# A change to a kernel

A Trainium2 kernel in raw Bass. Each change is traced through the code before it is run; then its result is given, and at the end why.

## The inputs

From the reference program:

~~~python
kernel_name = 'mk_conv_preact_d2_conv_nchw256_d92bb9'
~~~

The reference program's inputs, by name, type and shape:

~~~text
x: float32 [4, 256, 80, 80]
L0_conv_w_off: float32 [18, 256, 3, 3]
L0_conv_w_deform: float32 [256, 256, 3, 3]
L1_conv_Wr: float32 [256, 4]
L1_conv_We: float32 [4, 256, 256]
L1_conv_Ws: float32 [1, 256, 256]
~~~

## The kernel

This version passes the check below. Parts that the changes do not touch are left out, as marked.

~~~python
from contextlib import ExitStack
import concourse.bass as bass
from concourse import mybir
F32 = mybir.dt.float32
BF16 = mybir.dt.bfloat16
I32 = mybir.dt.int32
U32 = mybir.dt.uint32
ALU = mybir.AluOpType
ACT = mybir.ActivationFunctionType
AX = mybir.AxisListType
P = 128
IMAGES, CH, SIDE = 4, 256, 80
HALVES = CH // P
TAPS = 9
PATCH = 16
STRIPS = SIDE // PATCH
COLS = SIDE // PATCH
TILES = 2
PIX = PATCH * PATCH
STRIP_PIX = PATCH * SIDE
STRIP_TILES = COLS * TILES
EXPERTS = 4
OFFS = 2 * TAPS
GROUP = 8
RIM = 2
WIDE = SIDE + 2 * RIM
# ... lines 27 to 39 stand in the diff
PREP = 15
STAGE = 3 * HALVES
EPS = 1e-5
START = 1
class Step:
    def __init__(self, b):
        self.sample = b if 0 <= b < IMAGES else None
        self.table = b + 1 if 0 <= b + 1 < IMAGES else None
        self.refill = b + 2 if b + 2 < IMAGES else None
        self.expert = b - 1 if 0 <= b - 1 < IMAGES else None
        self.only_refill = b == -2
# ... lines 51 to 59 stand in the diff
        if step.refill is not None:
            at[i, "x"] = n
            n += 1
        if step.sample is not None:
            at[i, "x1"] = n
            n += 1
    return at
GN_A, GN_B, GN_C = 4, 4, 3
GN_OPS = GN_A + GN_B + GN_C
def build(nc, x, w_offset, w_deform, w_router, w_expert, w_shared, ident, group_mean, position,
          strip_row, first_wins, sum_parts, out):
    chain_of = gn_chains()
    tables = [nc.dram_tensor(f"table{b}", [ENTRIES, 2 * CH], F32, kind="Internal") for b in range(IMAGES)]
    with ExitStack() as ctx:
        def sb(name, shape, dt=F32):
            return ctx.enter_context(nc.sbuf_tensor(name, shape, dt))
        def pb(name, shape):
            return ctx.enter_context(nc.psum_tensor(name, shape, F32))
        def sem(name):
            return ctx.enter_context(nc.semaphore(name))
        idn = sb("idn", [P, P])
        idn_bf = sb("idn_bf", [P, P], BF16)
        gmean = sb("gmean", [P, P])
        posc = sb("posc", [P, 2, STRIP_TILES * TAPS])
        srow = sb("srow", [P, STRIPS])
        order = sb("order", [P, TILES, EXPERTS])
        woff = sb("woff", [P, TAPS * HALVES, P // QUADS])
        pick = sb("pick", [P, OFFS])
        wdef = sb("wdef", [P, TAPS * HALVES, CH])
        wrt = sb("wrt", [P, HALVES, EXPERTS])
# ... lines 90 to 104 stand in the diff
        weight = [sb(f"weight{j}", [P, TILES, TAPS, 4]) for j in range(COLS)]
        corners = sb("corners", [P, RING, 4 * CH])
        val = sb("val", [P, 2, HALVES, PIX])
        x1 = sb("x1", [P, STRIP_RING, HALVES, PATCH, SIDE])
        stat_x1 = sb("stat_x1", [P, HALVES, STRIPS * COLS, 6])
        xn = sb("xn", [P, HALVES, PIX])
        xm = sb("xm", [P, 2, HALVES, PIX])
        top = sb("top", [P, TILES])
        score = sb("score", [P, TILES, EXPERTS])
        mask = sb("mask", [P, TILES, EXPERTS], BF16)
# ... lines 115 to 135 stand in the diff
        zeroed = sem("zeroed")
        consts_made = sem("consts_made")
        rim_out = sem("rim_out")
        x_in = [sem(f"x_in{i}") for i in range(STRIPS)]
        x_stats = sem("x_stats")
        gn_dve = sem("gn_dve")
        gn_sums = sem("gn_sums")
        gn_root = sem("gn_root")
        staged = sem("staged")
        part_done = sem("part_done")
        part_copied = sem("part_copied")
# ... lines 147 to 153 stand in the diff
        unit_free = sem("unit_free")
        unit_taken = sem("unit_taken")
        scaled = sem("scaled")
        blended = sem("blended")
        val_ready = sem("val_ready")
        conv_done = sem("conv_done")
        resid_in = sem("resid_in")
        x1_done = sem("x1_done")
        x1_stats = sem("x1_stats")
        xn_ready = sem("xn_ready")
        logits_done = sem("logits_done")
        routed = sem("routed")
        mask_done = sem("mask_done")
        xm_ready = sem("xm_ready")
        moe_done = sem("moe_done")
        out_ready = sem("out_ready")
        out_stored = sem("out_stored")
        ROUTE = 5
# ... lines 172 to 178 stand in the diff
        }
        def start(eng, name):
            for counter, unit in started[name]:
                eng.sem_inc(counter, START * unit)
        def reuse(n, l):
            return n if isinstance(l, int) and l == 0 else n - 1
        block = ctx.enter_context(nc.Block())
        @block.sync
        def _(sp):
            start(sp, "sync")
            sp.dma_start(idn[:, :], ident).then_inc(consts_in, 16)
            sp.dma_start(gmean[:, :], group_mean).then_inc(consts_in, 16)
# ... lines 191 to 201 left out
            def rims():
                zeros = strip[0:WIDE, 0, :, :].rearrange("p r c -> p (r c)")
                for t in tables:
                    last = ENTRIES - WIDE
# ... lines 206 to 209 left out
            def strip_body(step, s, last):
                if step.sample is not None:
                    q = STRIPS * step.sample + s
                    if step.expert is not None:
                        sp.wait_ge(out_stored, 16 * START + (q - STRIPS) * 16)
                    sp.dma_start(x1[:, bass.ds(q % STRIP_RING, 1), :, :, :].rearrange("p o h r c -> p (o h) (r c)"),
                                 x[step.sample, :, :, bass.ds(STRIP_PIX * s, STRIP_PIX)].rearrange("h p n -> p h n")
                                 ).then_inc(resid_in, 16)
                if last and step.refill is not None:
                    if step.table is not None:
                        sp.wait_ge(staged, STAGE * STRIPS * (step.table + 1))
                    for i in range(STRIPS):
                        if step.sample is not None:
                            sp.wait_ge(conv_done, START + PAIRS * (STRIPS * step.sample + s) + 2 * i + 1)
# ... lines 224 to 237 stand in the diff
                    sp.dma_start(out[step.expert, :, :, bass.ds(STRIP_PIX * s, STRIP_PIX)].rearrange("h p n -> p h n"),
# ... lines 239 to 245 stand in the diff
                    sp.dma_start(wexp[:, :, :], w_expert).then_inc(weights_in, 16)
                    sp.dma_start(xm[:, 0, :, :], w_shared).then_inc(weights_in, 16)
            sp.wait_ge(out_stored, 16 * START + 16 * STRIPS * IMAGES)
        @block.gpsimd
        def _(pool):
            nc.gpsimd.memset(strip[:, :, :, :], 0.0).then_inc(zeroed, 1)
# ... lines 252 to 258 left out
            def strip_body(step, s, last):
                q = STRIPS * step.sample + s
                for j in range(COLS):
                    g = COLS * q + j
                    tile = STRIP_TILES * s + TILES * j
                    nc.gpsimd.tensor_copy(entry[j][:, :, :], entry_img[:, bass.ds(tile, TILES), :]).then_inc(picked, 1)
                    nc.gpsimd.tensor_copy(weight[j][:, :, :, :].rearrange("p t k c -> p t (k c)"),
                                          weight_img[:, bass.ds(tile, TILES), :, :].rearrange("p t k c -> p t (k c)")
                                          ).then_inc(picked, 1)
                    pool.wait_ge(picked, 2 * (g + 1))
                    for v in range(UNITS // COLS):
                        k, t = divmod(v, TILES)
                        local = UNITS // COLS * j + v
                        pool.wait_ge(unit_free, UNITS * q + local + 1).then_inc(unit_taken, 1)
                        nc.gpsimd.indirect_dma_start(
                            corners[:, local % RING, :], None, tables[step.sample][:, :],
                            bass.IndirectOffsetOnAxis(ap=entry[j][:, t, k:k + 1], axis=0),
                        ).then_inc(gathered[local % RING], 16)
            for step in STEPS:
# ... lines 278 to 285 stand in the diff
            act.wait_ge(zeroed, ZEROED)
            def scale_corner(q, l):
                j, k = divmod(l % PAIRS, TAPS)
                for t in range(TILES):
                    local = TILES * (l % PAIRS) + t
                    act.wait_ge(gathered[local % RING], 16 * (UNITS // RING * (q + l // PAIRS) + local // RING + 1))
                    c = corners[:, local % RING, 0:CH]
                    nc.scalar.activation(c, c, ACT.Identity, bias=zero[:, 0:1],
                                         scale=weight[j][:, t, k, 0:1]).then_inc(scaled, 1)
# ... lines 295 to 301 left out
            def stage(s, piece, edge_row):
# ... lines 303 to 305 left out
                if piece == 0:
                    nc.scalar.activation(strip[:, h, 1:1 + PATCH, cols], xin[:, h, bass.ds(PATCH * s + 1, PATCH), :],
                                         ACT.Identity, bias=shift_x[:, h:h + 1], scale=sc).then_inc(staged, 1)
                elif piece == 1:
                    bias = zero[:, 0:1] if edge_row else shift_x[:, h:h + 1]
                    nc.scalar.activation(strip[:, h, 0:1, cols], xin[:, h, bass.ds(PATCH * s, 1), :],
                                         ACT.Identity, bias=bias, scale=sc).then_inc(staged, 1)
                else:
# ... lines 314 to 319 stand in the diff
            def strip_body(i, step, s, last):
                for j in range(COLS):
                    for k in range(TAPS):
                        l = TAPS * j + k
                        if step.sample is not None:
                            q = STRIPS * step.sample + s
                            if not (last and l + 3 >= PAIRS):
# ... lines 327 to 357 stand in the diff
                                    gn_take_root(chain_of[i, "x"])
                                if k == 8:
                                    act.wait_ge(gn_dve, GN_OPS * (chain_of[i, "x"] + 1))
                                    if step.table is not None:
                                        act.wait_ge(offs_done, STRIPS * (step.table + 1))
                                    else:
                                        act.wait_ge(rim_out, 16 * 4 * IMAGES)
                                    for piece in range(STAGE):
                                        stage(0, piece, True)
                            elif not last and step.table is not None and 2 <= k < 2 + STAGE:
# ... lines 368 to 378 stand in the diff
        def _(pe):
            start(pe, "tensor")
            pe.wait_ge(consts_in, 16 * CONSTS)
            def turn_pair(q, l):
                n = PAIRS * q + l
                l = l % PAIRS
                pe.wait_ge(val_ready, START + reuse(n, l))
                for t in range(TILES):
                    pe.wait_ge(blended, 6 * n + 5 + t)
                    unit = (TILES * l + t) % RING
                    for h in range(HALVES):
                        mm = nc.tensor.transpose(p_turn[l % 2][:, PIX * h + P * t:PIX * h + P * (t + 1)],
# ... lines 391 to 405 left out
            def offset_part(q, l):
                j, i = divmod(l, PART_SLOTS)
                g = COLS * q + j
                if i < PART_ROUNDS:
                    if i == 0:
                        pe.wait_ge(part_copied, START + g)
                    for kh in range(QUADS * i, min(QUADS * (i + 1), TAPS * HALVES)):
# ... lines 413 to 415 left out
                        mm = nc.tensor.matmul(p_part[c:c + P // QUADS, 0:PIX], woff[:, kh, :],
                                              strip[:, h, row:row + PATCH, col:col + PATCH],
                                              start=(i == 0), stop=(kh + QUADS >= TAPS * HALVES))
                    if i == PART_ROUNDS - 1:
                        mm.then_inc(part_done, 1)
                elif i == PART_ROUNDS + 1:
                    pe.wait_ge(part_copied, START + g + 1)
                    for t in range(TILES):
                        at = OFFS * (TILES * j + t)
                        mm = nc.tensor.matmul(p_offs[:, at:at + OFFS], part[:, P * t:P * (t + 1)], pick[:, :],
# ... lines 426 to 480 stand in the diff
                    pe.wait_ge(staged, STAGE * (q + 1))
                    pe.wait_ge(prepped, START + PREP * q)
                for j in range(COLS):
                    for k in range(TAPS):
                        l = TAPS * j + k
                        if step.sample is not None:
                            q = STRIPS * step.sample + s
                            if not (last and l + 1 >= PAIRS):
                                turn_pair(q, l + 1)
# ... lines 490 to 513 stand in the diff
            start(dve, "vector")
            dve.wait_ge(consts_in, 16 * CONSTS)
            nc.vector.tensor_copy(idn_bf[:, :], idn[:, :]).then_inc(consts_made, 1)
            def blend(q, l):
                n = PAIRS * q + l
# ... lines 519 to 531 left out
            def finish_patch(q, s, j):
                g = COLS * q + j
                dve.wait_ge(conv_done, START + TAPS * (g + 1))
                if j == 0:
                    dve.wait_ge(resid_in, 16 * (q + 1))
                at = x1[:, bass.ds(q % STRIP_RING, 1), :, :, PATCH * j:PATCH * (j + 1)].rearrange(
                    "p o h r c -> p (o h) r c")
                nc.vector.tensor_tensor(at, p_acc[j % 2][:, :].rearrange("p (h r c) -> p h r c", h=HALVES, c=PATCH),
                                        at, ALU.add).then_inc(x1_done, 1)
                dve.wait_ge(x1_done, START + g + 1)
                for h in range(HALVES):
                    nc.vector.bn_stats(stat_x1[:, h, bass.ds(COLS * s + j, 1), :],
                                       x1[:, bass.ds(q % STRIP_RING, 1), h, :, PATCH * j:PATCH * (j + 1)]
                                       .rearrange("p o r c -> p (o r) c")).then_inc(x1_stats, 1)
            def prepare(q, s, op):
# ... lines 547 to 552 left out
                if op == 0:
                    ins = nc.vector.scalar_tensor_tensor(out=pyx[:, 0, :], in0=posc[:, 0, :], scalar=srow[:, bass.ds(s, 1)],
                                                         in1=offs[:, 0, :], op0=ALU.add, op1=ALU.add)
                elif op == 1:
                    ins = nc.vector.tensor_tensor(pyx[:, 1, :], posc[:, 1, :], offs[:, 1, :], ALU.add)
                elif op == 2:
                    ins = nc.vector.tensor_scalar(pyx[:, :, :], pyx[:, :, :], float(-RIM), SIDE + 0.5, ALU.max, ALU.min)
                elif op == 3:
                    ins = nc.vector.tensor_copy(whole[:, :, :], pyx[:, :, :])
                elif op == 4:
                    ins = nc.vector.tensor_copy(floor[:, :, :], whole[:, :, :])
                elif op == 5:
                    ins = nc.vector.tensor_tensor(tmp[:, :, :], floor[:, :, :], pyx[:, :, :], ALU.is_gt)
                elif op == 6:
                    ins = nc.vector.tensor_tensor(floor[:, :, :], floor[:, :, :], tmp[:, :, :], ALU.subtract)
# ... lines 568 to 580 stand in the diff
                    wx = w_far if c // 2 else w_near
                    ins = nc.vector.tensor_tensor(weight_img[:, row, :, c].rearrange("p t k -> p (t k)"),
# ... lines 583 to 589 stand in the diff
                dve.wait_ge(routed, ROUTE * g + 1)
                nc.vector.tensor_tensor(score[:, :, :], logits, best, ALU.is_ge).then_inc(routed, 1)
                dve.wait_ge(routed, ROUTE * g + 2)
                nc.vector.tensor_tensor(score[:, :, :], score[:, :, :], order[:, :, :], ALU.mult).then_inc(routed, 1)
# ... lines 594 to 609 stand in the diff
                at = x1[:, bass.ds(q % STRIP_RING, 1), :, :, PATCH * j:PATCH * (j + 1)].rearrange(
                    "p o h r c -> p (o h) r c")
                nc.vector.tensor_tensor(at, p_moe[:, :].rearrange("p (h r c) -> p h r c", h=HALVES, c=PATCH),
                                        at, ALU.add).then_inc(out_ready, 1)
            def x_stat(image, n):
# ... lines 615 to 617 left out
                rows = STAT_PIX // SIDE
                at = 1 + PATCH * i + rows * c
                nc.vector.bn_stats(stat_x[:, h, STRIP_PIX // STAT_PIX * i + c, :],
                                   xin[:, h, at:at + rows, :].rearrange("p r c -> p (r c)")).then_inc(x_stats, 1)
            def gn_before(chain, stats):
                base = GN_OPS * chain
                for h in range(HALVES):
                    nc.vector.bn_aggr(mv[:, h, :], stats[:, h, :, :].rearrange("p n v -> p (n v)")).then_inc(gn_dve, 1)
                dve.wait_ge(gn_dve, base + 2)
                nc.vector.tensor_tensor(sq[:, :], mv[:, :, 0], mv[:, :, 0], ALU.mult).then_inc(gn_dve, 1)
                dve.wait_ge(gn_dve, base + 3)
                nc.vector.tensor_tensor(mv[:, :, 1], mv[:, :, 1], sq[:, :], ALU.add).then_inc(gn_dve, 1)
# ... lines 630 to 636 stand in the diff
                nc.vector.tensor_tensor(gvar[:, :], gmv[:, :, 1], gsq[:, :], ALU.subtract).then_inc(gn_dve, 1)
                dve.wait_ge(gn_dve, base + 3)
                nc.vector.tensor_scalar(gvar[:, :], gvar[:, :], EPS, None, ALU.add).then_inc(gn_dve, 1)
            def gn_after(chain, scale, shift, below):
                base = GN_OPS * chain + GN_A + GN_B
                dve.wait_ge(gn_root, chain + 1)
                nc.vector.reciprocal(scale[:, :], root[:, :]).then_inc(gn_dve, 1)
                dve.wait_ge(gn_dve, base + 1)
                nc.vector.scalar_tensor_tensor(out=shift[:, :], in0=gmv[:, :, 0], scalar=-1.0, in1=scale[:, :],
                                               op0=ALU.mult, op1=ALU.mult).then_inc(gn_dve, 1)
                dve.wait_ge(gn_dve, base + 2)
                if below:
                    nc.vector.tensor_copy(shift_below[:, 0:STRIPS - 1, :],
                                          shift[:, :].rearrange("p (o h) -> p o h", o=1)
# ... lines 651 to 660 stand in the diff
                            for op in range(2 * k, min(2 * k + 2, PREP)):
# ... lines 662 to 672 stand in the diff
                                for n in range(2 * (l - TAPS - 2), 2 * (l - TAPS - 2) + 2):
                                    x_stat(step.refill, n)
                            if l == TAPS * (COLS - 1) + 3:
                                dve.wait_ge(x_stats, HALVES * STAT_PIECES * (step.refill + 1))
                                gn_before(chain_of[i, "x"], stat_x)
                            if l == TAPS * (COLS - 1) + 5:
# ... lines 679 to 699 stand in the diff
                    gn_after(chain_of[i, "x1"], scale_x1, shift_x1, False)
def kernel(x, L0_conv_w_off, L0_conv_w_deform, L1_conv_Wr, L1_conv_We, L1_conv_Ws):
    import numpy as np
    import concourse.bacc as bacc
    from concourse.bass_utils import run_bass_kernel_spmd
    p = np.arange(P)
    tile = np.arange(STRIP_TILES)[None, :, None]
    tap = np.arange(TAPS)[None, None, :]
    py = (tile % TILES) * 8 + p[:, None, None] // PATCH + tap // 3 - 1
# ... lines 709 to 737 left out
~~~

## The check

Each version is built for the chip and then run in the instruction-level simulator with its race detector on. The run must end, and the outputs must be finite and agree with the reference within bounds. A version can fail by a data race, a semaphore race, a deadlock, NaN or inf, wrong values, a read of memory that it has not written, or a refusal by the build. The simulator fills memory that was never written with NaN and refuses most reads of bytes that still belong to an earlier tile.

## Change 1, to the kernel above

~~~diff
--- before.py
+++ after.py
@@ -27,13 +27,15 @@
 ENTRIES = (SIDE + 2 * RIM - 1) * WIDE
 TROW = 112
 TURNS = WIDE * PATCH // TROW
-CHUNK = 3
+CHUNK = 2
+CHUNKS = TURNS // CHUNK
 PAIRS = COLS * TAPS
 UNITS = PAIRS * TILES
 RING = 9
 STRIP_RING = STRIPS + 1
 QUADS = 4
 PART_ROUNDS = -(-TAPS * HALVES // QUADS)
+CHUNK_SLOTS = 6
 PART_SLOTS = PART_ROUNDS + 2
 STAT_PIX = 320
 STAT_PIECES = SIDE * SIDE // STAT_PIX
@@ -51,9 +53,10 @@
 STEPS = [Step(b) for b in range(-2, IMAGES + 1)]
 def each_strip(eng, step, body):
     if not step.only_refill:
-        with eng.Fori(0, STRIPS - 1) as s:
-            body(s, False)
-    body(STRIPS - 1, True)
+        body(0, True, False)
+        with eng.Fori(1, STRIPS - 1) as s:
+            body(s, False, False)
+    body(STRIPS - 1, False, True)
 def gn_chains():
     at, n = {}, 0
     for i, step in enumerate(STEPS):
@@ -90,15 +93,15 @@
         wexp = sb("wexp", [P, EXPERTS * HALVES, CH])
         xin = sb("xin", [P, HALVES, SIDE + 2, SIDE])
         strip = sb("strip", [P, HALVES, PATCH + 2, WIDE])
-        turned = sb("turned", [TROW, CHUNK, CH])
+        turned = sb("turned", [TROW, 2, CHUNK, CH])
         stat_x = sb("stat_x", [P, HALVES, STAT_PIECES, 6])
         part = sb("part", [P, PIX])
         pyx = sb("pyx", [P, 2, STRIP_TILES * TAPS])
         whole = sb("whole", [P, 2, STRIP_TILES * TAPS], I32)
         floor = sb("floor", [P, 2, STRIP_TILES * TAPS])
         tmp = whole[:, :, :].bitcast(F32)
-        w_far = sb("w_far", [P, 2, STRIP_TILES * TAPS])
-        w_near = pyx
+        w_far = pyx
+        w_near = floor
         entry_img = sb("entry_img", [P, STRIPS * STRIP_TILES, TAPS], U32)
         weight_img = sb("weight_img", [P, STRIPS * STRIP_TILES, TAPS, 4])
         entry = [sb(f"entry{j}", [P, TILES, TAPS], U32) for j in range(COLS)]
@@ -115,21 +118,21 @@
         mv = sb("mv", [P, HALVES, 2])
         sq = sb("sq", [P, HALVES])
         gmv = sb("gmv", [P, HALVES, 2])
-        gsq = sb("gsq", [P, HALVES])
+        gsq = sq
         gvar = sb("gvar", [P, HALVES])
-        root = sb("root", [P, HALVES])
-        scale_x = sb("scale_x", [P, HALVES])
-        shift_x = sb("shift_x", [P, HALVES])
+        root = gvar
+        affine = sb("affine", [P, 4, HALVES])
+        scale_x, shift_x, scale_x1, shift_x1 = (affine[:, n, :] for n in range(4))
         shift_below = sb("shift_below", [P, STRIPS, HALVES])
         zero = sb("zero", [P, 1])
-        scale_x1 = sb("scale_x1", [P, HALVES])
-        shift_x1 = sb("shift_x1", [P, HALVES])
         p_turn = [pb(f"p_turn{i}", [P, HALVES * PIX]) for i in range(2)]
         p_acc = [pb(f"p_acc{i}", [P, HALVES * PIX]) for i in range(2)]
         p_part = pb("p_part", [P, PIX + STRIP_TILES * OFFS])
         p_offs = p_part[:, PIX:PIX + STRIP_TILES * OFFS]
-        p_table = pb("p_table", [P, CH])
-        p_mask = pb("p_mask", [P, 2, PIX])
+        p_table = pb("p_table", [P, CHUNK, CH])
+        p_route = pb("p_route", [P, 512])
+        p_logits = p_route[:, 0:TILES * EXPERTS]
+        p_mask = p_route[:, P:512].bitcast(BF16).rearrange("p (e n) -> p e n", e=EXPERTS - 1)
         p_moe = pb("p_moe", [P, HALVES * PIX])
         consts_in = sem("consts_in")
         weights_in = sem("weights_in")
@@ -147,7 +150,7 @@
         offs_done = sem("offs_done")
         table_turned = sem("table_turned")
         table_copied = sem("table_copied")
-        table_out = sem("table_out")
+        table_out = [sem(f"table_out{i}") for i in range(2)]
         prepped = sem("prepped")
         picked = sem("picked")
         gathered = [sem(f"gathered{i}") for i in range(RING)]
@@ -172,7 +175,7 @@
         ZEROED = 6
         CONSTS = 8
         started = {
-            "sync": [(table_out, 16), (out_stored, 16)],
+            "sync": [(table_out[0], 16), (table_out[1], 16), (out_stored, 16)],
             "scalar": [(val_ready, 1), (part_copied, 1), (table_copied, 1)],
             "tensor": [(conv_done, 1), (mask_done, 1), (moe_done, 1)],
             "vector": [(x1_done, 1), (xm_ready, 1), (out_ready, 1), (prepped, 1)],
@@ -224,14 +227,14 @@
                         load_x(step.refill, i)
                 if step.table is not None:
                     t = tables[step.table]
-                    for c in range(TURNS // CHUNK):
-                        sp.wait_ge(table_copied, START + TURNS * (STRIPS * step.table + s) + CHUNK * (c + 1))
+                    for c in range(CHUNKS):
+                        sp.wait_ge(table_copied, START + CHUNKS * (STRIPS * step.table + s) + c + 1)
                         f = (PATCH * s + RIM) * WIDE + TROW * CHUNK * c
-                        src = turned[:, :, :]
+                        src = turned[:, c % 2, :, :]
                         sp.dma_start(t[bass.ds(f, TROW * CHUNK), 0:CH].rearrange("(i p) c -> p i c", p=TROW),
-                                     src).then_inc(table_out, 16)
+                                     src).then_inc(table_out[c % 2], 16)
                         sp.dma_start(t[bass.ds(f - WIDE, TROW * CHUNK), CH:2 * CH].rearrange("(i p) c -> p i c", p=TROW),
-                                     src).then_inc(table_out, 16)
+                                     src).then_inc(table_out[c % 2], 16)
                 if step.expert is not None:
                     q = STRIPS * step.expert + s
                     sp.wait_ge(out_ready, START + COLS * (q + 1))
@@ -239,7 +242,7 @@
                                  x1[:, bass.ds(q % STRIP_RING, 1), :, :, :].rearrange("p o h r c -> p (o h) (r c)")
                                  ).then_inc(out_stored, 16)
             for i, step in enumerate(STEPS):
-                each_strip(sp, step, lambda s, last: strip_body(step, s, last))
+                each_strip(sp, step, lambda s, first, last: strip_body(step, s, last))
                 if step.only_refill:
                     rims()
                     sp.dma_start(wdef[:, :, :], w_deform).then_inc(weights_in, 16)
@@ -278,8 +281,9 @@
                 if step.sample is not None:
                     pool.wait_ge(prepped, START + PREP * STRIPS * (step.sample + 1))
                     pool.wait_ge(rim_out, 16 * 4 * IMAGES)
-                    pool.wait_ge(table_out, 16 * START + 16 * 2 * (TURNS // CHUNK) * STRIPS * (step.sample + 1))
-                    each_strip(pool, step, lambda s, last: strip_body(step, s, last))
+                    for half in range(2):
+                        pool.wait_ge(table_out[half], 16 * START + 16 * CHUNKS * STRIPS * (step.sample + 1))
+                    each_strip(pool, step, lambda s, first, last: strip_body(step, s, last))
         @block.scalar
         def _(act):
             start(act, "scalar")
@@ -314,6 +318,19 @@
                     nc.scalar.activation(strip[:, h, 1 + PATCH:2 + PATCH, cols],
                                          xin[:, h, bass.ds(PATCH * (s + 1) + 1, 1), :], ACT.Identity,
                                          bias=shift_below[:, bass.ds(s, 1), h], scale=sc).then_inc(staged, 1)
+            def normalize_patch(q, j):
+                g = COLS * q + j
+                q, j = q + j // COLS, j % COLS
+                act.wait_ge(xm_ready, START + (EXPERTS - 1) * g)
+                if not (isinstance(g, int) and g == 0):
+                    act.wait_ge(moe_done, START + EXPERTS * (g - 1) + 1)
+                for h in range(HALVES):
+                    nc.scalar.activation(
+                        xn[:, h, :].rearrange("p (r c) -> p r c", c=PATCH),
+                        x1[:, bass.ds(q % STRIP_RING, 1), h, :, PATCH * j:PATCH * (j + 1)]
+                        .rearrange("p o r c -> p (o r) c"),
+                        ACT.Identity, bias=shift_x1[:, h:h + 1], scale=scale_x1[:, h:h + 1]
+                    ).then_inc(xn_ready, 1)
             def gn_take_root(chain):
                 act.wait_ge(gn_dve, GN_OPS * chain + GN_A + GN_B)
                 nc.scalar.activation(root[:, :], gvar[:, :], ACT.Sqrt).then_inc(gn_root, 1)
@@ -327,31 +344,19 @@
                                 scale_corner(q, l + 3)
                             if not (last and l + 1 >= PAIRS):
                                 copy_val(q, l + 1)
-                        if step.table is not None and j < TURNS // CHUNK and k % 3 == 1:
+                        if step.table is not None and l < CHUNK_SLOTS * CHUNKS and l % CHUNK_SLOTS == 1:
+                            c = l // CHUNK_SLOTS
                             q = STRIPS * step.table + s
-                            turn = CHUNK * j + k // 3
-                            act.wait_ge(table_turned, TURNS * q + turn + 1)
-                            if k == 1:
-                                act.wait_ge(table_out, 16 * START + 16 * 2 * (TURNS // CHUNK * q + j))
-                            nc.scalar.activation(turned[:, turn % CHUNK, :], p_table[0:TROW, :],
+                            act.wait_ge(table_turned, CHUNKS * q + c + 1)
+                            act.wait_ge(table_out[c % 2], 16 * START + 16 * 2 * (CHUNKS // 2 * q + c // 2))
+                            nc.scalar.activation(turned[:, c % 2, :, :], p_table[0:TROW, :, :],
                                                  ACT.Copy).then_inc(table_copied, 1)
                         if step.table is not None and l < PART_SLOTS * COLS and l % PART_SLOTS == PART_ROUNDS:
                             g = COLS * (STRIPS * step.table + s) + l // PART_SLOTS
                             act.wait_ge(part_done, g + 1)
                             nc.scalar.activation(part[:, :], p_part[:, 0:PIX], ACT.Copy).then_inc(part_copied, 1)
-                        if step.expert is not None and k == 0:
-                            q = STRIPS * step.expert + s
-                            g = COLS * q + j
-                            if j == 0:
-                                act.wait_ge(gn_dve, GN_OPS * (chain_of[i - 1, "x1"] + 1))
-                            act.wait_ge(xm_ready, START + EXPERTS * g)
-                            for h in range(HALVES):
-                                nc.scalar.activation(
-                                    xn[:, h, :].rearrange("p (r c) -> p r c", c=PATCH),
-                                    x1[:, bass.ds(q % STRIP_RING, 1), h, :, PATCH * j:PATCH * (j + 1)]
-                                    .rearrange("p o r c -> p (o r) c"),
-                                    ACT.Identity, bias=shift_x1[:, h:h + 1], scale=scale_x1[:, h:h + 1]
-                                ).then_inc(xn_ready, 1)
+                        if step.expert is not None and k == 6 and not (last and j == COLS - 1):
+                            normalize_patch(STRIPS * step.expert + s, j + 1)
                         if j == COLS - 1:
                             if last and step.refill is not None:
                                 if k == 5:
@@ -368,11 +373,14 @@
                                 act.wait_ge(offs_done, STRIPS * step.table + s + 1)
                                 stage(s + 1, k - 2, False)
             for i, step in enumerate(STEPS):
+                if step.expert is not None:
+                    act.wait_ge(gn_dve, GN_OPS * (chain_of[i - 1, "x1"] + 1))
+                    normalize_patch(STRIPS * step.expert, 0)
                 if step.sample is not None:
                     for l in range(3):
                         scale_corner(STRIPS * step.sample, l)
                     copy_val(STRIPS * step.sample, 0)
-                each_strip(act, step, lambda s, last: strip_body(i, step, s, last))
+                each_strip(act, step, lambda s, first, last: strip_body(i, step, s, last))
                 if step.sample is not None:
                     gn_take_root(chain_of[i, "x1"])
         @block.tensor
@@ -426,55 +434,63 @@
                                               start=True, stop=True)
                     if j == COLS - 1:
                         mm.then_inc(offs_done, 1)
-            def table_turn(q, turn):
-                pe.wait_ge(table_copied, START + TURNS * q + turn)
-                for h in range(HALVES):
-                    rows = strip[:, h, :, :].rearrange("p r c -> p (r c)")
-                    at = WIDE + TROW * turn
-                    mm = nc.tensor.transpose(p_table[0:TROW, P * h:P * (h + 1)],
-                                             rows[:, at:at + TROW], idn[:, :])
+            def table_turn(q, c):
+                pe.wait_ge(table_copied, START + CHUNKS * q + c)
+                for i in range(CHUNK):
+                    for h in range(HALVES):
+                        rows = strip[:, h, :, :].rearrange("p r c -> p (r c)")
+                        at = WIDE + TROW * (CHUNK * c + i)
+                        mm = nc.tensor.transpose(p_table[0:TROW, i, P * h:P * (h + 1)],
+                                                 rows[:, at:at + TROW], idn[:, :])
                 mm.then_inc(table_turned, 1)
             def gn_group_sums(chain, tables_done):
                 pe.wait_ge(gn_dve, GN_OPS * chain + GN_A)
                 pe.wait_ge(table_copied, START + tables_done)
-                nc.tensor.matmul(p_table[:, 0:2 * HALVES], gmean[:, :],
+                nc.tensor.matmul(p_table[:, 0, 0:2 * HALVES], gmean[:, :],
                                  mv[:, :, :].rearrange("p h v -> p (h v)"), start=True, stop=True
                                  ).then_inc(gn_sums, 1)
-            def expert_part(q, j, k):
-                g = COLS * q + j
-                if k == 1:
+            def logits(g):
+                pe.wait_ge(xn_ready, HALVES * (g + 1))
+                for t in range(TILES):
+                    for h in range(HALVES):
+                        mm = nc.tensor.matmul(p_logits[:, EXPERTS * t:EXPERTS * (t + 1)], xn[:, h, P * t:P * (t + 1)],
+                                              wrt[:, h, :], start=(h == 0), stop=(h == HALVES - 1))
+                mm.then_inc(logits_done, 1)
+            def spread_masks(g):
+                pe.wait_ge(routed, ROUTE * (g + 1))
+                for e in range(1, EXPERTS):
+                    for t in range(TILES):
+                        mm = nc.tensor.transpose(p_mask[:, e - 1, P * t:P * (t + 1)],
+                                                 mask[:, t, e:e + 1].to_broadcast([P, P]), idn_bf[:, :])
+                mm.then_inc(mask_done, 1)
+            def expert_products(g, e):
+                if e == 0:
                     pe.wait_ge(xn_ready, HALVES * (g + 1))
                     pe.wait_ge(out_ready, START + g)
-                    for t in range(TILES):
-                        for h in range(HALVES):
-                            mm = nc.tensor.matmul(p_moe[:, EXPERTS * t:EXPERTS * (t + 1)], xn[:, h, P * t:P * (t + 1)],
-                                                  wrt[:, h, :], start=(h == 0), stop=(h == HALVES - 1))
-                    mm.then_inc(logits_done, 1)
-                if k == 3 or k == 5:
-                    if k == 5:
-                        expert_products(g, 0)
-                        expert_products(g, 1)
-                    first = k - 3
-                    pe.wait_ge(routed, ROUTE * (g + 1))
-                    pe.wait_ge(xm_ready, START + EXPERTS * g + first)
-                    for e in range(2):
-                        for t in range(TILES):
-                            mm = nc.tensor.matmul(p_mask[:, e, P * t:P * (t + 1)],
-                                                  mask[:, t, first + e:first + e + 1].to_broadcast([P, P]),
-                                                  idn_bf[:, :], start=True, stop=True)
-                    mm.then_inc(mask_done, 1)
-                if k == 7:
-                    expert_products(g, 2)
-                    expert_products(g, 3)
-            def expert_products(g, e):
-                pe.wait_ge(xm_ready, START + EXPERTS * g + e + 1)
+                else:
+                    pe.wait_ge(xm_ready, START + (EXPERTS - 1) * g + e)
                 for m in range(HALVES):
                     for h in range(HALVES):
+                        pixels = xm[:, (e - 1) % 2, h, :] if e else xn[:, h, :]
                         mm = nc.tensor.matmul(p_moe[:, PIX * m:PIX * (m + 1)],
-                                              wexp[:, HALVES * e + h, P * m:P * (m + 1)], xm[:, e % 2, h, :],
+                                              wexp[:, HALVES * e + h, P * m:P * (m + 1)], pixels,
                                               start=(e == 0 and h == 0 and m == 0), stop=(e == EXPERTS - 1),
                                               skip_group_check=True)
                 mm.then_inc(moe_done, 1)
+            def expert_part(q, j, k, last):
+                g = COLS * q + j
+                if k == 0:
+                    expert_products(g, 0)
+                if k == 1:
+                    spread_masks(g)
+                if k == 3:
+                    expert_products(g, 1)
+                if k == 5:
+                    expert_products(g, 2)
+                if k == 7:
+                    if not (last and j == COLS - 1):
+                        logits(g + 1)
+                    expert_products(g, 3)
             def strip_body(i, step, s, last):
                 if step.table is not None:
                     q = STRIPS * step.table + s
@@ -490,24 +506,26 @@
                             conv_pair(q, l)
                         if step.table is not None and j < COLS - 1:
                             q = STRIPS * step.table + s
-                            if k % 3 == 0:
-                                table_turn(q, CHUNK * j + k // 3)
+                            if l % CHUNK_SLOTS == 0:
+                                table_turn(q, l // CHUNK_SLOTS)
                             if l < PART_SLOTS * COLS:
                                 offset_part(q, l)
                         if step.expert is not None:
-                            expert_part(STRIPS * step.expert + s, j, k)
+                            expert_part(STRIPS * step.expert + s, j, k, last)
                         if last and step.refill is not None and l == TAPS * (COLS - 1) + 4:
-                            done = 0 if step.table is None else TURNS * STRIPS * (step.table + 1)
+                            done = 0 if step.table is None else CHUNKS * STRIPS * (step.table + 1)
                             gn_group_sums(chain_of[i, "x"], done)
             for i, step in enumerate(STEPS):
                 if step.sample is not None:
                     if step.sample == 0:
                         pe.wait_ge(weights_in, 16 * 3)
-                        pe.wait_ge(consts_made, 2)
+                        pe.wait_ge(consts_made, 3)
                     turn_pair(STRIPS * step.sample, 0)
-                each_strip(pe, step, lambda s, last: strip_body(i, step, s, last))
+                if step.expert is not None:
+                    logits(COLS * STRIPS * step.expert)
+                each_strip(pe, step, lambda s, first, last: strip_body(i, step, s, last))
                 if step.sample is not None:
-                    tables_done = TURNS * STRIPS * min(step.sample + 2, IMAGES)
+                    tables_done = CHUNKS * STRIPS * min(step.sample + 2, IMAGES)
                     gn_group_sums(chain_of[i, "x1"], tables_done)
         @block.vector
         def _(dve):
@@ -568,13 +586,13 @@
                 elif op == 7:
                     ins = nc.vector.tensor_tensor(w_far[:, :, :], pyx[:, :, :], floor[:, :, :], ALU.subtract)
                 elif op == 8:
-                    ins = nc.vector.tensor_scalar(w_near[:, :, :], w_far[:, :, :], -1.0, 1.0, ALU.mult, ALU.add)
-                elif op == 9:
                     ins = nc.vector.scalar_tensor_tensor(out=tmp[:, 0, :], in0=floor[:, 0, :], scalar=float(WIDE),
                                                          in1=floor[:, 1, :], op0=ALU.mult, op1=ALU.add)
-                elif op == 10:
+                elif op == 9:
                     ins = nc.vector.tensor_scalar(entry_img[:, row, :].rearrange("p t k -> p (t k)"), tmp[:, 0, :],
                                                   float(RIM * WIDE + RIM), None, ALU.add)
+                elif op == 10:
+                    ins = nc.vector.tensor_scalar(w_near[:, :, :], w_far[:, :, :], -1.0, 1.0, ALU.mult, ALU.add)
                 else:
                     c = op - 11
                     wy = w_far if c % 2 else w_near
@@ -583,7 +601,7 @@
                                                   wy[:, 0, :], wx[:, 1, :], ALU.mult)
                 ins.then_inc(prepped, 1)
             def route(g):
-                logits = p_moe[:, 0:TILES * EXPERTS].rearrange("p (t e) -> p t e", e=EXPERTS)
+                logits = p_logits.rearrange("p (t e) -> p t e", e=EXPERTS)
                 best = top[:, :].rearrange("p (t o) -> p t o", o=1).to_broadcast([P, TILES, EXPERTS])
                 dve.wait_ge(logits_done, g + 1)
                 nc.vector.tensor_reduce(top[:, :], logits, AX.X, ALU.max).then_inc(routed, 1)
@@ -594,16 +612,14 @@
                 dve.wait_ge(routed, ROUTE * g + 3)
                 nc.vector.tensor_reduce(top[:, :], score[:, :, :], AX.X, ALU.max).then_inc(routed, 1)
                 dve.wait_ge(routed, ROUTE * g + 4)
-                dve.wait_ge(mask_done, START + 2 * g)
+                dve.wait_ge(mask_done, START + g)
                 nc.vector.tensor_tensor(mask[:, :, :], score[:, :, :], best, ALU.is_equal).then_inc(routed, 1)
-            def mask_pixels(g, pair):
-                for e in range(2):
-                    if e == 0:
-                        dve.wait_ge(mask_done, START + 2 * g + pair + 1)
-                    dve.wait_ge(moe_done, START + (EXPERTS * g + 2 * pair + e - 1 if pair or e else EXPERTS * g))
-                    nc.vector.tensor_tensor(xm[:, e, :, :], xn[:, :, :],
-                                            p_mask[:, e:e + 1, :].to_broadcast([P, HALVES, PIX]),
-                                            ALU.mult).then_inc(xm_ready, 1)
+            def mask_pixels(g, e):
+                dve.wait_ge(mask_done, START + g + 1)
+                dve.wait_ge(moe_done, START + EXPERTS * g + (2 if e == 3 else 0))
+                nc.vector.tensor_tensor(xm[:, (e - 1) % 2, :, :], xn[:, :, :],
+                                        p_mask[:, e - 1:e, :].to_broadcast([P, HALVES, PIX]),
+                                        ALU.mult).then_inc(xm_ready, 1)
             def finish_output(q, j):
                 g = COLS * q + j
                 dve.wait_ge(moe_done, START + EXPERTS * (g + 1))
@@ -630,7 +646,7 @@
             def gn_middle(chain):
                 base = GN_OPS * chain + GN_A
                 dve.wait_ge(gn_sums, chain + 1)
-                nc.vector.tensor_copy(gmv[:, :, :].rearrange("p h v -> p (h v)"), p_table[:, 0:2 * HALVES]).then_inc(gn_dve, 1)
+                nc.vector.tensor_copy(gmv[:, :, :].rearrange("p h v -> p (h v)"), p_table[:, 0, 0:2 * HALVES]).then_inc(gn_dve, 1)
                 dve.wait_ge(gn_dve, base + 1)
                 nc.vector.tensor_tensor(gsq[:, :], gmv[:, :, 0], gmv[:, :, 0], ALU.mult).then_inc(gn_dve, 1)
                 dve.wait_ge(gn_dve, base + 2)
@@ -651,10 +667,12 @@
                                           .to_broadcast([P, STRIPS - 1, HALVES])).then_inc(gn_dve, 1)
                 else:
                     nc.vector.tensor_copy(sq[:, :], shift[:, :]).then_inc(gn_dve, 1)
-            def strip_body(i, step, s, last):
+            def strip_body(i, step, s, first, last):
                 for j in range(COLS):
                     for k in range(TAPS):
                         l = TAPS * j + k
+                        if step.sample is not None and l == 0 and not first:
+                            finish_patch(STRIPS * step.sample + s - 1, s - 1, COLS - 1)
                         if step.sample is not None and not (last and l + 2 >= PAIRS):
                             blend(STRIPS * step.sample + s, l + 2)
                         if step.table is not None and j == COLS - 1:
@@ -662,11 +680,11 @@
                                 prepare(STRIPS * step.table + s, s, op)
                         if step.expert is not None:
                             q = STRIPS * step.expert + s
-                            if k == 2:
-                                route(COLS * q + j)
-                            if k == 4 or k == 6:
-                                mask_pixels(COLS * q + j, k // 2 - 2)
+                            if k == 2 or k == 3 or k == 5:
+                                mask_pixels(COLS * q + j, (k + 1) // 2)
                             if k == 8:
+                                if not (last and j == COLS - 1):
+                                    route(COLS * q + j + 1)
                                 finish_output(q, j)
                         if last and step.refill is not None:
                             if TAPS + 2 <= l < TAPS + 2 + 20:
@@ -679,21 +697,27 @@
                                 gn_middle(chain_of[i, "x"])
                             if l == TAPS * (COLS - 1) + 7:
                                 gn_after(chain_of[i, "x"], scale_x, shift_x, True)
-                        if step.sample is not None and k == TAPS - 1:
-                            finish_patch(STRIPS * step.sample + s, s, j)
+                        if step.sample is not None and k == 0 and j:
+                            finish_patch(STRIPS * step.sample + s, s, j - 1)
             for i, step in enumerate(STEPS):
                 if step.sample is not None:
                     for l in range(2):
                         blend(STRIPS * step.sample, l)
-                each_strip(dve, step, lambda s, last: strip_body(i, step, s, last))
+                if step.expert is not None:
+                    route(COLS * STRIPS * step.expert)
+                each_strip(dve, step, lambda s, first, last: strip_body(i, step, s, first, last))
                 if step.only_refill:
                     dve.wait_ge(weights_in, 16 * 3)
-                    nc.vector.tensor_tensor(
-                        wexp[:, :, :].rearrange("p (e h) n -> p e (h n)", e=EXPERTS),
-                        wexp[:, :, :].rearrange("p (e h) n -> p e (h n)", e=EXPERTS),
-                        xm[:, 0:1, :, :].rearrange("p o h n -> p o (h n)").to_broadcast([P, EXPERTS, HALVES * CH]),
-                        ALU.add).then_inc(consts_made, 1)
+                    by_expert = wexp[:, :, :].rearrange("p (e h) n -> p e (h n)", e=EXPERTS)
+                    nc.vector.tensor_tensor(by_expert[:, 1:EXPERTS, :], by_expert[:, 1:EXPERTS, :],
+                                            by_expert[:, 0:1, :].to_broadcast([P, EXPERTS - 1, HALVES * CH]),
+                                            ALU.subtract).then_inc(consts_made, 1)
+                    dve.wait_ge(consts_made, 2)
+                    nc.vector.tensor_tensor(wexp[:, 0:HALVES, :].rearrange("p h n -> p (h n)"),
+                                            wexp[:, 0:HALVES, :].rearrange("p h n -> p (h n)"),
+                                            xm[:, 0, :, :].rearrange("p h n -> p (h n)"), ALU.add).then_inc(consts_made, 1)
                 if step.sample is not None:
+                    finish_patch(STRIPS * step.sample + STRIPS - 1, STRIPS - 1, COLS - 1)
                     dve.wait_ge(x1_stats, HALVES * COLS * STRIPS * (step.sample + 1))
                     gn_before(chain_of[i, "x1"], stat_x1)
                     gn_middle(chain_of[i, "x1"])
~~~

### Trace

1. The diff, hunk by hunk.
- Constants: `CHUNK = 2`, `CHUNKS = 6` (TURNS = 84*16/112 = 12), `CHUNK_SLOTS = 6`.
- `each_strip`: strip 0 is peeled, and the body takes `first`.
- SBUF: `turned` gains two halves. `w_far = pyx`, `w_near = floor`, `gsq = sq`, `root = gvar`, and four vectors become views of `affine`.
- PSUM: `p_table` is [P,2,256]; `p_route` holds logits and bf16 masks.
- Semaphores: `table_out` splits in two; `mask_done` is one per patch; `xm_ready` is three per patch.
- Sync and Pool: new counts.
- Scalar: `normalize_patch` runs one patch ahead; one table copy per chunk.
- Tensor: `table_turn`, `logits`, `spread_masks`, `expert_products`.
- Vector: op order in `prepare`, `mask_pixels`, later `finish_patch`, new `wexp` arithmetic.

2. Space. The PSUM rows are p_turn 2, p_acc 2, p_part 436 words (1), p_table 512 words (1), p_route 1 and p_moe 1, which makes 8 banks. SBUF bytes: consts through `pick` 4428, wdef 18432, wrt 32, wexp 8192, xin 52480, strip 12096, turned 4096, stat_x 960, part 1024, pyx/whole/floor 2160, images 9000, entry/weight 1800, corners 36864, val 4096, x1 61440, stat_x1 1200, xn 2048, xm 4096, small ones about 180. The sum is about 224624, against 229376 active. The version before sums to about 224336, already above 208 KiB, so that reserve is not charged in full here. Net growth is +1024-720-16 = 288 bytes. The exact limit is not printed, so a small risk remains.

3. Table path. Does each chunk meet its partner? PE runs `table_turn` at l = 0,6,...,30, all with j<4. ACT copies at l = 1,7,...,31. The turn waits `START + CHUNKS*q + c`, so the prior copy is finished; the copy waits `CHUNKS*q + c + 1`. For c=2, q=0 ACT waits table_out[0] >= 16+32*1, exactly the two DMAs of c=0. For q=1, c=0 it waits 16+32*3, the three uses in strip 0. Pool's total per half and strip is 3*2*16 = `16*CHUNKS`. No wait can be filled by a later use, because that use needs this copy first.

4. Can sync be late in the last strip? It waits for conv_done up to `2*i + 1` = 9 before the table DMAs. ACT first needs one of those DMAs at l=13 (c=2). Pair index 8 is finished on PE before that, with no need of ACT's l=13. No cycle forms.

5. `prepare`. Op 7 writes pyx in place as the fraction. Op 8 reads floor into tmp, op 9 makes the entry, and only op 10 overwrites floor with `1 - w_far`. Ops 11 to 14 read both. The order of values is right. The waits between ops are in lines 547-552, left out, so whether ops 11+ wait for op 10 cannot be read.

6. Group norm aliases. `gsq` is written after `base + 1`, past every read of the old sq. ACT's Sqrt overwrites gvar after `GN_A + GN_B`, and DVE's reciprocal waits `gn_root`. The next chain writes gvar only behind its own gn_dve waits. The copy to sq in the x1 chain is followed by a wait of base+2 before sq is written again. These hold. p_table rereads: the next step's `turn_pair` needs blends that DVE issues after `gn_middle`, before any new `table_turn`.

7. p_route. Does `logits(g+1)` at PE k=7 hit DVE's mask reads? It waits `xn_ready` 2(g+2), which ACT gives only after `xm_ready` START+3(g+1), hence after all three mask reads of g. `spread_masks` waits routed 5(g+1), past both logits reads. The Trainium skill's PSUM page says 2-byte transposes write slots in pairs and clear the bank's bits. Runs here are 128 elements at 4-byte-aligned starts, and no logits sum is open then. Input and output are both bf16.

8. xn and xm. Patch g+1 overwrites xn after all three mask products of g and after moe_done `START + 4g + 1`, product 0; PE issued the logits of g before that, and the skill states that matmuls complete in program order. xm slots are e=1→0, 2→1, 3→0; e=3 waits START+4g+2, so product 1 has read slot 0. For e=1 and 2 all four products of g-1 are finished.

9. A cycle in one patch? The chain is PE k=0 product 0, k=1 masks; DVE k=2,3; PE k=3,5; DVE k=5 needs product 1 (PE k=3); ACT k=6 needs DVE k=5; PE k=7 logits needs ACT k=6; DVE k=8 needs PE k=7; PE k=0 next needs out_ready from DVE k=8. PE's `turn_pair(l+1)` at k=7 needs only the blend of DVE's k=6. Each edge points forward. For j=4 in a middle strip, `q + j // COLS` gives strip q+1, column 0. The last patch skips on all three engines.

10. Step boundary. ACT normalizes patch 25e before `scale_corner`; PE turns pair 0 and then waits xn_ready; DVE blends 0 and 1 and then routes. ACT depends only on the finished gn chain and previous patches. Three pairs scale six units, within RING 9. This runs.

11. Delayed `finish_patch`. Strip s, column 4 is finished at l=0 of s+1, or after the last strip and before `gn_before`; strip 0 is skipped by `first`. Counts run g = 0..24 in order. Columns 4 and 0 both use p_acc[0], so patch 0 must wait for x1_done of g-1. That wait is in left-out lines 391-405; the alternation within the old loop has the same 4→0 reuse, and `reuse` gives exactly g for index 0. If it waits for g, DVE reaches the finish after conv_done of pair 44, which PE gives before it needs the result. No deadlock follows. The x1 slot is not reloaded: a load uses q%6, last held by q-6, whose store is awaited.

12. Weights. DVE forms We-W0 for e=1..3, waits consts_made 2 (the idn_bf copy and this op), then W0+Ws into e=0. PE waits 3. Output is xn(W0+Ws) + sum of mask_e xn(We-W0), equal to the old sum when the mask is one-hot, which `order` and the `is_equal` are built for. The p_moe start flag fires once, so its m=1 columns find clear bits and overwrite.

13. Weighing: nothing printed fails. The riskiest new access is the look-ahead write of p_logits beside masks in one bank, closed by `act.wait_ge(xm_ready, START + (EXPERTS - 1) * g)`. Unseen `prepare` waits, the bf16 view of a PSUM slice and the near-full SBUF leave some doubt. The forecast is a pass.

Verdict before the run: it passes the check (chance of passing: 80 in 100).

### Result

The version passed the check.

## Why change 1 passed

A near version failed with a semaphore race:

~~~text
SemaphoreRace: Activation (I-6657) waits for semaphore $120 table_out >= 48, which can be met by SP (I-88) (incremented it to 32), SP (I-89) (incremented it to 48) and also by SP (I-91) (incremented it to 64), SP (I-92) (incremented it to 80): on hardware the wait may pass after either.
~~~

From that version to this one:

~~~diff
--- before.py
+++ after.py
@@ -151,5 +151,5 @@
         table_turned = sem("table_turned")
         table_copied = sem("table_copied")
-        table_out = sem("table_out")
+        table_out = [sem(f"table_out{i}") for i in range(2)]
         prepped = sem("prepped")
         picked = sem("picked")
@@ -176,5 +176,5 @@
         CONSTS = 8
         started = {
-            "sync": [(table_out, 16), (out_stored, 16)],
+            "sync": [(table_out[0], 16), (table_out[1], 16), (out_stored, 16)],
             "scalar": [(val_ready, 1), (part_copied, 1), (table_copied, 1)],
             "tensor": [(conv_done, 1), (mask_done, 1), (moe_done, 1)],
@@ -233,7 +233,7 @@
                         src = turned[:, c % 2, :, :]
                         sp.dma_start(t[bass.ds(f, TROW * CHUNK), 0:CH].rearrange("(i p) c -> p i c", p=TROW),
-                                     src).then_inc(table_out, 16)
+                                     src).then_inc(table_out[c % 2], 16)
                         sp.dma_start(t[bass.ds(f - WIDE, TROW * CHUNK), CH:2 * CH].rearrange("(i p) c -> p i c", p=TROW),
-                                     src).then_inc(table_out, 16)
+                                     src).then_inc(table_out[c % 2], 16)
                 if step.expert is not None:
                     q = STRIPS * step.expert + s
@@ -282,5 +282,6 @@
                     pool.wait_ge(prepped, START + PREP * STRIPS * (step.sample + 1))
                     pool.wait_ge(rim_out, 16 * 4 * IMAGES)
-                    pool.wait_ge(table_out, 16 * START + 16 * 2 * CHUNKS * STRIPS * (step.sample + 1))
+                    for half in range(2):
+                        pool.wait_ge(table_out[half], 16 * START + 16 * CHUNKS * STRIPS * (step.sample + 1))
                     each_strip(pool, step, lambda s, first, last: strip_body(step, s, last))
         @block.scalar
@@ -345,8 +346,9 @@
                                 copy_val(q, l + 1)
                         if step.table is not None and l < CHUNK_SLOTS * CHUNKS and l % CHUNK_SLOTS == 1:
-                            n = CHUNKS * (STRIPS * step.table + s) + l // CHUNK_SLOTS
-                            act.wait_ge(table_turned, n + 1)
-                            act.wait_ge(table_out, 16 * START + 16 * 2 * (n - 1 if l // CHUNK_SLOTS else n))
-                            nc.scalar.activation(turned[:, l // CHUNK_SLOTS % 2, :, :], p_table[0:TROW, :, :],
+                            c = l // CHUNK_SLOTS
+                            q = STRIPS * step.table + s
+                            act.wait_ge(table_turned, CHUNKS * q + c + 1)
+                            act.wait_ge(table_out[c % 2], 16 * START + 16 * 2 * (CHUNKS // 2 * q + c // 2))
+                            nc.scalar.activation(turned[:, c % 2, :, :], p_table[0:TROW, :, :],
                                                  ACT.Copy).then_inc(table_copied, 1)
                         if step.table is not None and l < PART_SLOTS * COLS and l % PART_SLOTS == PART_ROUNDS:
~~~

The weak point is reuse of the two halves of `turned`. With c = 2, ACT overwrites half 0, so both chunk-0 DMAs must have finished reading it, while chunk 1's DMAs may still be in flight.

The near version had one semaphore and waited `16 * START + 16 * 2 * (n - 1 ...)`. For n = 2 that is 48, the value in the message. I-88 and I-89 raise it to 32 and 48. I-91 and I-92, likely chunk 1's pair, raise it to 64 and 80 and need only the chunk-1 copy, which ACT has already made. The message states the rule: the wait may pass after either. The Trainium skill's DMA page gives the hardware reason: a transfer's increments come from engines that finish independently, so a later DMA can fill the count while an earlier one is unfinished.

Here `.then_inc(table_out[c % 2], 16)` and `act.wait_ge(table_out[c % 2], ... (CHUNKS // 2 * q + c // 2))` make that wait 48 on `table_out[0]`. Its next increments belong to chunk 2, which sync issues only after `table_copied` counts the very copy behind this wait. No later DMA can fill the count. The first wait of strip 1 is 16 + 32*3 = 112, all three uses of strip 0.

The trace in hindsight. Step 3 decided it: it recounted the waits and gave the reason, "that use needs this copy first". Step 13 ranks the p_logits look-ahead as riskiest; the near run points to `table_out`, which step 3 had already closed.

Step 6 is false in "the next step's `turn_pair` needs blends": the step with b = -1 has `sample` None, so it has no `turn_pair`. There `pe.wait_ge(staged, STAGE * (q + 1))` protects `p_table`, since ACT stages only after `gn_dve` reaches `GN_OPS * (chain + 1)`.

Step 9 is false in saying that `turn_pair` "needs only the blend": the printed `pe.wait_ge(val_ready, START + reuse(n, l))` is a second wait, met by ACT's copies of earlier pairs, so its edge points forward too.

Steps 5 and 11 rested on left-out lines. `reuse` itself is printed and gives what step 11 says; that the left-out `p_acc` wait uses it was assumed. The pass settles for the checker the space doubt of step 2, the waits of `prepare`, the bf16 view of `p_route` and the `p_acc` reuse; nothing here was run on a chip.

To carry over. When a buffer fed to DMAs is split into halves, check for each reuse wait whether the other half's in-flight DMAs increment the same semaphore; with one semaphore per half, also check that its next increment is ordered after the wait or after the increments that the wait counts.
